# A change to a kernel

A Trainium2 kernel in raw Bass. Each change is traced through the code before it is run; then its result is given, and at the end why.

## The inputs

From the reference program:

~~~python
kernel_name = 'mk_adj_preln_d1_adj_r2_b2a7dd'
_drawn_inputs = setup_inputs
def setup_inputs(seed: int=0):
    np.random.seed(seed)
    _w = jnp.asarray
    def _rec_inputs():
        import jax
        import jax.numpy as jnp
        _gk = jax.random.key(seed)
        x = 7.22e-05 + 1 * jax.random.normal(jax.random.fold_in(_gk, 1), (4096, 512), jnp.float32)
        _a = jax.random.bernoulli(jax.random.fold_in(_gk, 2), 0.00195312, (4096, 4096))
        _a = jnp.logical_or(_a, jnp.swapaxes(_a, -1, -2))
        _a = jnp.logical_or(_a, jnp.eye(4096, dtype=bool))
        _af = _a.astype(jnp.float32)
        adj = _af
        return (x, adj)
    x, adj = _rec_inputs()
    def _L0_gnn_setup():
        import jax, jax.numpy as jnp
        import numpy as np
        N = 4096
        D = 512
        key = jax.random.key(seed)
        ks = jax.random.split(key, 13)
        w_scale = 1.0 / np.sqrt(D)
        inp = {'query': jax.random.normal(ks[0], (N, D), dtype=jnp.float32), 'key': jax.random.normal(ks[1], (N, D), dtype=jnp.float32), 'value': jax.random.normal(ks[2], (N, D), dtype=jnp.float32), 'adj_matrix': jax.random.randint(ks[3], (N, N), 0, 2).astype(jnp.float32), 'Wq': jax.random.normal(ks[4], (D, D), dtype=jnp.float32) * w_scale, 'bq': jax.random.normal(ks[5], (D,), dtype=jnp.float32) * 0.01, 'Wk': jax.random.normal(ks[6], (D, D), dtype=jnp.float32) * w_scale, 'bk': jax.random.normal(ks[7], (D,), dtype=jnp.float32) * 0.01, 'Wv': jax.random.normal(ks[8], (D, D), dtype=jnp.float32) * w_scale, 'bv': jax.random.normal(ks[9], (D,), dtype=jnp.float32) * 0.01, 'Wm': jax.random.normal(ks[10], (D, D), dtype=jnp.float32) * w_scale, 'bm': jax.random.normal(ks[11], (D,), dtype=jnp.float32) * 0.01}
        return inp
    _L0_gnn_all = _L0_gnn_setup()
    _L0_gnn_in = {k: v for k, v in _L0_gnn_all.items() if k in ('key', 'value', 'Wq', 'bq', 'Wk', 'bk', 'Wv', 'bv', 'Wm', 'bm')}
    del _L0_gnn_all
    return {'x': x, 'adj': adj, 'L0_gnn_key': _L0_gnn_in['key'], 'L0_gnn_value': _L0_gnn_in['value'], 'L0_gnn_Wq': _L0_gnn_in['Wq'], 'L0_gnn_bq': _L0_gnn_in['bq'], 'L0_gnn_Wk': _L0_gnn_in['Wk'], 'L0_gnn_bk': _L0_gnn_in['bk'], 'L0_gnn_Wv': _L0_gnn_in['Wv'], 'L0_gnn_bv': _L0_gnn_in['bv'], 'L0_gnn_Wm': _L0_gnn_in['Wm'], 'L0_gnn_bm': _L0_gnn_in['bm']}
def setup_inputs(seed=0):
    import zlib
    import numpy as np
    out = dict(_drawn_inputs(seed))
    spreads = {}
    factors = {'L0_gnn_bq': 64.0, 'L0_gnn_bk': 64.0, 'L0_gnn_bv': 6.089, 'L0_gnn_bm': 5.69}
    for name, (base, spread) in spreads.items():
        noise = np.random.default_rng([zlib.crc32(name.encode()), seed]).standard_normal(out[name].shape)
        drawn = base * np.exp(spread * noise) if base else spread * noise
        out[name] = jnp.asarray(drawn.astype(out[name].dtype))
    for name, factor in factors.items():
        out[name] = (out[name] * factor).astype(out[name].dtype)
    return out
~~~

## The kernel

This version passes the check below. Parts that the changes do not touch are left out, as marked.

~~~python
import concourse.bass as bass
from concourse import mybir
from contextlib import ExitStack
def adjacency_attention(nc, x, adj, key, value, Wq, bq, Wk, bk, Wv, bv, Wm, bm, out):
    fp32 = mybir.dt.float32
    fp16 = mybir.dt.float16
    bf16 = mybir.dt.bfloat16
    i32 = mybir.dt.int32
    ALU = mybir.AluOpType
    ACT = mybir.ActivationFunctionType
    X = mybir.AxisListType.X
    ABSMAX = bass.bass_isa.ReduceOp.absmax
    P = 128
    N, D = x.shape
    M = key.shape[0]
    ND = D // P
    CW = 512
    CM = CW // P
    NC = M // CW
    NB = N // P
    STEPS = NB * NC
    PASS = 2 * NC
    NPASS = STEPS // PASS
    LAG_T = 9
    LAG_V = 10
    NPAIR = NC // 2
    ADJ_SLOTS = 4
    EPS = 1e-5
    ROOT = float(N) ** 0.5
    TOP = 8192.0
    PSCALE = 16384.0
    EXPONENT = 0x7F800000
    assert ROOT == 64.0 and NC == 8 and N % (2 * P) == 0 and M % CW == 0 and D == 4 * P
    ctx = ExitStack()
    with ctx:
        def sb(name, shape, dt=fp32):
            return ctx.enter_context(nc.sbuf_tensor(name, shape, dt))
        def sem(name):
            return ctx.enter_context(nc.semaphore(name))
        Kbuf = sb("Kbuf", [P, NC * 2048])
        Vbuf = sb("Vbuf", [P, M // P * D])
        Zbuf = sb("Zbuf", [P, 2, NC * CW])
        adjb = sb("adjb", [P, ADJ_SLOTS, CW])
        A_sb = sb("A_sb", [P, 2, ND, D], fp16)
        B_sb = sb("B_sb", [P, 2, ND, D], fp16)
        xq = sb("xq", [P, D])
        ho = sb("ho", [P, 2, ND, P], fp16)
        osb = sb("osb", [P, D])
        xr = sb("xr", [P, D])
        qT = sb("qT", [P, 2, 2, ND, P], fp16)
        pT = sb("pT", [P, 2, 2, CM, P], fp16)
        drop = sb("drop", [P, CW])
        qbias = sb("qbias", [P, D])
        obias = sb("obias", [P, D])
        ident = sb("ident", [P, P])
        bqc = sb("bqc", [P, ND])
        bkc = sb("bkc", [P, ND])
        bvc = sb("bvc", [P, ND])
        wcol = sb("wcol", [P, ND + 1])
        wpair = sb("wpair", [P, ND, 2], fp16)
        ksum = sb("ksum", [P, NC])
# ... lines 62 to 73 left out
        rs = sb("rs", [P, 2, 4])
        unit = sb("unit", [P, 2])
        cmx = sb("cmx", [P, 2, NC])
        smx = sb("smx", [P, 2, 3])
        psums = sb("psums", [P, 2, NPAIR])
        rsum = sb("rsum", [P, 2])
        def bank(name):
            return ctx.enter_context(nc.psum_tensor(name, [P, 512], fp32))
        S = [bank("S0"), bank("S1")]
        T = [bank("T0"), bank("T1")]
        O = [bank("O0"), bank("O1")]
        M0, M1 = bank("M0"), bank("M1")
        z0, z1 = Zbuf[:, 0, :], Zbuf[:, 1, :]
        def weight(z, at):
            return z[:, at:at + ND * D].rearrange("p (k d) -> p k d", k=ND)
        Wq_sb, Wk_sb = weight(z0, 0), weight(z0, ND * D)
        Wv_sb = weight(z1, 0)
        Wm_sb = weight(B_sb[:, :, :, :].rearrange("p a k d -> p (a k d)").bitcast(fp32), 0)
        WmT = weight(z0, ND * D)
        bqrep = pT[:, :, :, :, :].rearrange("p a b m n -> p (a b m n)").bitcast(fp32)[:, 0:ND * P]\
            .rearrange("p (k n) -> p k n", k=ND)
        bvrep = osb[:, :].rearrange("p (k n) -> p k n", k=ND)
        START = [T[0], T[1], O[0], O[1]]
        FILLS = ["A"] * ND + ["Wm^T"] * ND + ["B"] * (ND - 1) + [0] * ND + ["B"] + [1] * ND + ["bias"]
        FIRST_KEYS = 2
        for g in range(FIRST_KEYS, NC):
            FILLS += [g] * ND
        ASIDE = {2 * ND + ND - 1 + ND: S[0], FILLS.index("bias"): S[1]}
        def bank_of(n):
            return ASIDE[n] if n in ASIDE else START[sum(k not in ASIDE for k in range(n)) % len(START)]
        def last_in_bank(n):
            return max((k for k in range(n) if bank_of(k) is bank_of(n)), default=None)
        def read_by_act(n):
            return FILLS[n] == "Wm^T"
        def reads(n, by_act):
            return sum(read_by_act(k) == by_act for k in range(n + 1))
        def last_fill(what):
            return max(n for n, f in enumerate(FILLS) if f == what)
        ACT_SQUARES = [4, 5, 6, 6]
        V_SQUARES = [1, 2, 3, 4, 5, 6, 8, 10]
        V_TILES = [0] * 8 + [4 * n for n in range(9)]
        V_FIRST = V_TILES.count(0) - 1
        HS = 512.0
        def k_stage(g):
            at = Kbuf[:, (g + 1) * 2048:(g + 2) * 2048] if g < NC - 1 else z1[:, 2048:4096]
            return at.rearrange("p (j d) -> p j d", j=CM)
        def k_pair(g, half, s):
            at = (g * 2 + half) * ND * CW + s * CW
            return Kbuf[:, :].bitcast(fp16)[:, at:at + CW]
        V_PARTS = [(g * CM, CM) for g in range(NC - 1)] + [(M // P - 4, 2), (M // P - 2, 1), (M // P - 1, 1)]
        def v_stage(j, n=1):
            if j >= M // P - 2:
                return (xr, osb)[j - (M // P - 2)][:, :]
            return Vbuf[:, (j + 2) * D:(j + 2 + n) * D]
        def v_pair(j, half):
            at = (2 * j + half) * D
            return Vbuf[:, :].bitcast(fp16)[:, at:at + D]
        def blk(ap, s):
            return ap[:, s * P:(s + 1) * P]
        w_in = [sem(f"w_in{k}") for k in range(ND)]
        m_in, wv_in, bm_in = sem("m_in"), sem("wv_in"), sem("bm_in")
        b_in = sem("b_in")
        k_in = [sem(f"k_in{g}") for g in range(NC)]
        v_in = [sem(f"v_in{g}") for g in range(len(V_PARTS))]
        x_in = sem("x_in")
        x2_in = sem("x2_in")
        adj_in = [sem(f"adj_in{s}") for s in range(ADJ_SLOTS)]
        stored = sem("stored")
        ident_ready = sem("ident_ready")
# ... lines 143 to 185 left out
        q_ready = sem("q_ready")
        scores_done = sem("scores_done")
        z1_ready = sem("z1_ready")
        abs_ready = sem("abs_ready")
        drop_ready = sem("drop_ready")
        cmax_ready = sem("cmax_ready")
        rowmax_ready = sem("rowmax_ready")
        smax_ready = sem("smax_ready")
        exp_done = sem("exp_done")
        pT_done = sem("pT_done")
        p_hi = sem("p_hi")
        p_lo = sem("p_lo")
        pv_done = sem("pv_done")
        rsum_ready = sem("rsum_ready")
        osb_ready = sem("osb_ready")
        oTp_done = sem("oTp_done")
        oT_ready = sem("oT_ready")
        outp_done = sem("outp_done")
        xr_ready = sem("xr_ready")
        res_ready = sem("res_ready")
        Q_SMALL = 10
        def wait(eng, s, v):
            if not (isinstance(v, int) and v <= 0):
                eng.wait_ge(s, v)
        class Step:
            def __init__(self, i, j):
                self.t, self.j, self.c, self.p = PASS * i + j, j, j % NC, (j // NC) % 2
                self.b = 2 * i + j // NC
                fixed = isinstance(i, int)
                t, b = (self.t, self.b) if fixed else (PASS + j, 2 + j // NC)
                late = fixed and i > 0
                self.has_scores = not late or t < STEPS
                self.has_max = t >= 1 and (not late or t - 1 < STEPS)
                self.has_T = t >= LAG_T and (not late or t - LAG_T < STEPS)
                self.has_V = t >= LAG_V and (not late or t - LAG_V < STEPS)
                self.has_prep = not late or b + 1 < NB
                self.has_exp = b >= 1 and (not late or b - 1 < NB)
                self.has_out = b >= 2 and (not late or b - 2 < NB)
                self.more_adj = not late or t + ADJ_SLOTS < STEPS
                self.more_x = not late or b + 2 < NB
                self.pair = NPAIR * 2 * i + (j - LAG_T) // 2
                self.adj_n = (PASS // ADJ_SLOTS) * i + j // ADJ_SLOTS
        def by_pool(j):
            return j % 4 == 3 and j > 3
        def in_pairs(eng, j):
            n = sum(by_pool(k) == by_pool(j) for k in range(j + 1))
            eng.wait_ge(v_ready2 if by_pool(j) else v_ready, n)
        LAST = LAG_V + 5
        FIRST = 2
        def run(engine, step):
            for i in range(FIRST):
                for j in range(PASS):
                    step(Step(i, j))
            with engine.Fori(FIRST, NPASS - 1) as i:
                for j in range(PASS):
                    step(Step(i, j))
            for j in range(PASS):
                step(Step(NPASS - 1, j))
            for j in range(LAST):
                step(Step(NPASS, j))
        block = ctx.enter_context(nc.Block())
        @block.sync
        def _(sp):
            def load_adj(b, c, slot):
                sp.dma_start(adjb[:, slot, :], adj[bass.ds(b * P, P), c * CW:(c + 1) * CW])\
                    .then_inc(adj_in[slot], 16)
            kv = key.rearrange("(g j p) d -> g p j d", p=P, j=CM)
            vv = value.rearrange("(j p) d -> p j d", p=P)
            wqv, wkv = [w.rearrange("(p k) d -> p k d", k=ND) for w in (Wq, Wk)]
            for k in range(ND):
                sp.dma_start(Wq_sb[:, k, :], wqv[:, k, :]).then_inc(w_in[k], 16)
                sp.dma_start(Wk_sb[:, k, :], wkv[:, k, :]).then_inc(w_in[k], 16)
            sp.dma_start(xq[:, :], x[0:P, :]).then_inc(x_in, 16)
            sp.dma_start(Wm_sb, Wm.rearrange("(k p) d -> p k d", p=P)).then_inc(m_in, 16)
            sp.dma_start(Wv_sb, Wv.rearrange("(p k) d -> p k d", k=ND)).then_inc(wv_in, 16)
            for g in range(NC):
                sp.dma_start(k_stage(g), kv[g, :, :, :]).then_inc(k_in[g], 16)
            for t in range(ADJ_SLOTS):
                load_adj(0, t, t)
            for g, (j, m) in enumerate(V_PARTS):
                if g == 4:
                    sp.wait_ge(qTp_done, 1)
                    sp.dma_start(xq[:, :], x[P:2 * P, :]).then_inc(x_in, 16)
                if g == len(V_PARTS) - 1:
                    sp.wait_ge(start_mm, last_fill("bias") + 1)
                sp.dma_start(v_stage(j, m).rearrange("p (j d) -> p j d", j=m), vv[:, j:j + m, :])\
                    .then_inc(v_in[g], 16)
            def step(s):
                if s.has_scores and s.more_adj:
                    wait(sp, z1_ready, s.t + 1)
                    load_adj(s.b + (s.c + ADJ_SLOTS) // NC, (s.c + ADJ_SLOTS) % NC, s.j % ADJ_SLOTS)
                if s.c == 0 and s.has_out:
                    o = s.b - 2
                    wait(sp, stored, 16 * o)
                    sp.dma_start(xr[:, :], x[bass.ds(o * P, P), :]).then_inc(x2_in, 16)
                if s.c == 6 and s.more_x:
                    wait(sp, qTp_done, s.b + 2)
                    sp.dma_start(xq[:, :], x[bass.ds((s.b + 2) * P, P), :]).then_inc(x_in, 16)
                if s.c == 7 and s.has_out:
                    o = s.b - 2
                    wait(sp, res_ready, o + 1)
                    sp.dma_start(out[bass.ds(o * P, P), :], xr[:, :]).then_inc(stored, 16)
            run(sp, step)
            sp.wait_ge(res_ready, NB)
            sp.dma_start(out[(NB - 1) * P:NB * P, :], xr[:, :]).then_inc(stored, 16)
            sp.wait_ge(stored, 16 * NB)
        @block.gpsimd
        def _(pool):
            pool.memset(mhalf[:, :], -0.5)
            pool.memset(half[:, :], 0.5)
            pool.memset(hscale[:, :], HS)
            pool.memset(eps[:, :], EPS)
            pool.memset(ident[:, :], 0.0).then_inc(ident_ready, 1)
            pool.wait_ge(ident_ready, 1)
            pool.affine_select(out=ident[:, :], in_=ident[:, :], compare_op=ALU.not_equal, fill=1.0,
                               base=0, pattern=[[-1, P]], channel_multiplier=1).then_inc(ident_ready, 1)
            def rstd_of(n):
                wait(pool, stats_ready, n)
                nc.gpsimd.tensor_tensor(rstd[:, 0:1], mv[:, 1:2], eps[:, :], ALU.add).then_inc(var_ready, 1)
                wait(pool, var_ready, n)
                nc.gpsimd.tensor_tensor(rstd[:, 1:2], rstd[:, 0:1], mhalf[:, :], ALU.pow).then_inc(root_ready, 1)
                wait(pool, root_ready, n)
                nc.gpsimd.tensor_tensor(rstd[:, 2:3], rstd[:, 1:2], hscale[:, :], ALU.mult).then_inc(rstd_ready, 1)
            rstd_of(1)
            def over_rows(dst, src, ready, done):
                wait(pool, *ready)
                nc.gpsimd.partition_all_reduce(dst, src, P, ABSMAX).then_inc(done, 1)
            over_rows(wmax[:, 1, 0:2], wmax[:, 0, 0:2], (wmax_ready, 1), wmax_all)
            over_rows(wst[:, 1:2], wst[:, 0:1], (w_small, 1), w_all)
            over_rows(wmax[:, 1, 2:4], wmax[:, 0, 2:4], (wmax_ready, 2), wmax_all)
            over_rows(kst[:, 2:3], kst[:, 0:1], (k_small, 1), k_root)
            pool.wait_ge(k_root, 1)
            nc.gpsimd.tensor_tensor(kst[:, 1:2], kst[:, 2:3], half[:, :], ALU.pow).then_inc(k_all, 1)
            def step(s):
                if s.c == 0 and s.has_prep:
                    rstd_of(s.b + 2)
                if isinstance(s.t, int) and s.t == V_FIRST - 1:
                    over_rows(vst[:, 2:3], vst[:, 0:1], (v_small, 1), v_root)
                    pool.wait_ge(v_root, 1)
                    nc.gpsimd.tensor_tensor(vst[:, 1:2], vst[:, 2:3], half[:, :], ALU.pow).then_inc(v_all, 1)
                if isinstance(s.t, int) and s.t < len(V_TILES) - 1:
                    for j in range(V_TILES[s.t], V_TILES[s.t + 1]):
                        if by_pool(j):
                            pool.wait_ge(v_hi, j + 1)
                            nc.gpsimd.tensor_scalar(v_stage(j), v_stage(j), vst[:, 4:5], None, ALU.mult).then_inc(v_scaled, 1)
                            pool.wait_ge(v_scaled, j // 4)
                            nc.gpsimd.tensor_tensor(v_pair(j, 1), v_stage(j), v_pair(j, 0), ALU.subtract)\
                                .then_inc(v_ready2, 1)
                if s.c == 2 and s.has_out:
                    wait(pool, x2_in, 16 * (s.b - 1))
                    nc.gpsimd.tensor_tensor(xr[:, :], xr[:, :], obias[:, :], ALU.add).then_inc(xr_ready, 1)
            run(pool, step)
        @block.tensor
        def _(pe):
            def split_product(ps, lhs, rhs, start, stop):
                nc.tensor.matmul(ps, lhs[0], rhs[0], start=start, stop=False)
                nc.tensor.matmul(ps, lhs[0], rhs[1], start=False, stop=False)
                return nc.tensor.matmul(ps, lhs[1], rhs[0], start=False, stop=stop)
            def transpose_x(n):
                wait(pe, xn_ready, n)
                wait(pe, q_ready, n - 1)
                for s in range(ND):
                    last = nc.tensor.transpose(blk(M0, s), blk(xq, s), ident[:, :])
                last.then_inc(xT_done, 1)
            def project_q(n, out_before):
                wait(pe, hT_ready, n)
                for h in range(2):
                    for s in range(ND):
                        nc.tensor.matmul(M0[:, 0:2], ho[:, h, s, :], wpair[:, s, :],
                                         start=(h == 0 and s == 0), stop=(h == 1 and s == ND - 1))
                wait(pe, res_ready, out_before)
                for s in range(ND):
                    last = split_product(M1[:, :], [ho[:, h, s, :] for h in range(2)],
                                         [A_sb[:, h, s, :] for h in range(2)], s == 0, s == ND - 1)
                last.then_inc(qp_done, 1)
            def transpose_q(n):
                wait(pe, q_scaled, n)
                for s in range(ND):
                    last = nc.tensor.transpose(blk(M0, s), blk(xq, s), ident[:, :])
                last.then_inc(qTp_done, 1)
            fill = 0
            def bank_of_next():
                before = last_in_bank(fill)
                if before is not None:
                    by_act = read_by_act(before)
                    pe.wait_ge(start_act if by_act else start_dve, reads(before, by_act))
                elif fill in ASIDE:
                    pe.wait_ge(aside_read, 2)
                return bank_of(fill)
            def filled(last):
                nonlocal fill
                last.then_inc(start_mm, 1)
                fill += 1
            for k in range(ND):
                pe.wait_ge(w_in[k], 32)
                for s in range(ND):
                    last = nc.tensor.matmul(START[s][:, :], Wq_sb[:, k, s * P:(s + 1) * P], Wk_sb[:, k, :],
                                            start=(k == 0), stop=(k == ND - 1))
                    if k == ND - 1:
                        filled(last)
            pe.wait_ge(reps_ready, 1)
            for k in range(ND):
                last = nc.tensor.matmul(S[0][:, :], bqrep[:, k, :], Wk_sb[:, k, :], start=(k == 0), stop=(k == ND - 1))
# ... lines 389 to 393 left out
            last.then_inc(aside_mm, 1)
            pe.wait_ge(ident_ready, 2)
            transpose_x(1)
            pe.wait_ge(m_in, 16)
            wmv = Wm_sb.rearrange("f s (e k) -> f s k e", k=ND)
            for k in range(ND):
# ... lines 400 to 402 left out
                filled(last)
            pe.wait_ge(start_dve, ND)
            pe.wait_ge(w_ready, 1)
            project_q(1, 0)
            pe.wait_ge(wv_in, 16)
            def product_b(s):
                ps = bank_of_next()
                if s == 0:
                    pe.wait_ge(start_act, ND)
                for k in range(ND):
                    last = nc.tensor.matmul(ps[:, :], Wv_sb[:, k, s * P:(s + 1) * P], WmT[:, k, :],
                                            start=(k == 0), stop=(k == ND - 1))
                filled(last)
            def transpose_key(g):
                pe.wait_ge(k_in[g], 16)
                for s in range(ND):
                    ps = bank_of_next()
                    for m in range(CM):
                        last = nc.tensor.transpose(blk(ps, m), k_stage(g)[:, m, s * P:(s + 1) * P], ident[:, :])
                    filled(last)
# ... lines 423 to 433 left out
            def step(s):
                if s.has_scores:
                    if s.c == 0:
                        wait(pe, q_ready, s.b + 1)
                    if isinstance(s.t, int) and s.t < NC:
                        n = last_fill(s.t)
                        if s.t < len(ASIDE):
                            n = max(n, sorted(ASIDE)[s.t])
                        pe.wait_ge(start_dve, reads(n, False))
                    wait(pe, z1_ready, s.t - 1)
                    for f in range(ND):
                        last = split_product(S[s.j % 2][:, :], [qT[:, s.p, h, f, :] for h in range(2)],
                                             [k_pair(s.c, h, f) for h in range(2)], f == 0, f == ND - 1)
                    last.then_inc(scores_done, 1)
                if isinstance(s.t, int) and s.t < NC - FIRST_KEYS:
                    transpose_key(s.t + FIRST_KEYS)
                if s.has_T:
                    ju = s.j - LAG_T
                    if ju % 2 == 0:
                        wait(pe, exp_done, s.pair + 1)
                    wait(pe, p_lo, s.t - LAG_T - 1)
                    probs = Zbuf[:, (ju // NC) % 2, (ju % NC) * CW:(ju % NC + 1) * CW]
                    for m in range(CM):
                        last = nc.tensor.transpose(blk(T[ju % 2], m), blk(probs, m), ident[:, :])
                    last.then_inc(pT_done, 1)
                if s.has_V:
                    jw = s.j - LAG_V
                    wait(pe, p_lo, s.t - LAG_V + 1)
                    if jw % NC == 0:
                        wait(pe, osb_ready, s.b - 2)
                    if isinstance(s.t, int) and s.t < LAG_V + NC:
                        for m in range(CM):
                            in_pairs(pe, (s.t - LAG_V) * CM + m)
                    for m in range(CM):
                        tile = (jw % NC) * CM + m
                        last = split_product(O[(jw // NC) % 2][:, :], [pT[:, jw % 2, h, m, :] for h in range(2)],
                                             [v_pair(tile, h) for h in range(2)],
                                             jw % NC == 0 and m == 0, jw % NC == NC - 1 and m == CM - 1)
                    last.then_inc(pv_done, 1)
                if s.c == 2 and s.has_prep:
                    transpose_x(s.b + 2)
                if s.c == 3 and s.has_prep:
                    project_q(s.b + 2, s.b - 2)
                if s.c == 4 and s.has_out:
                    o = s.b - 2
                    wait(pe, osb_ready, o + 1)
                    if s.has_prep:
                        wait(pe, q_small, Q_SMALL * (s.b + 1) + 1)
                    wait(pe, res_ready, o)
                    for f in range(ND):
                        last = nc.tensor.transpose(blk(M1, f), blk(osb, f), ident[:, :])
                    last.then_inc(oTp_done, 1)
                if s.c == 5 and s.has_prep:
                    transpose_q(s.b + 2)
                if s.c == 6 and s.has_out:
                    wait(pe, oT_ready, s.b - 1)
                    for f in range(ND):
                        last = split_product(M1[:, :], [ho[:, h, f, :] for h in range(2)],
                                             [B_sb[:, h, f, :] for h in range(2)], f == 0, f == ND - 1)
                    last.then_inc(outp_done, 1)
            run(pe, step)
        @block.scalar
        def _(act):
            act.dma_start(bqc[:, :], bq.rearrange("(p k) -> p k", k=ND)).then_inc(b_in, 16)
            act.dma_start(bkc[:, :], bk.rearrange("(p k) -> p k", k=ND)).then_inc(b_in, 16)
            act.dma_start(bvc[:, :], bv.rearrange("(p k) -> p k", k=ND)).then_inc(b_in, 16)
            act.dma_start(obias[:, :], bm.partition_broadcast(P)).then_inc(bm_in, 16)
            def h_T(n, out_before):
                wait(act, xT_done, n)
                wait(act, outp_done, out_before)
                nc.scalar.activation(ho[:, 0, :, :].rearrange("p s n -> p (s n)"), M0[:, :], ACT.Relu).then_inc(h_hi, 1)
            def q_high(n, p):
                wait(act, qTp_done, n)
                nc.scalar.activation(qT[:, p, 0, :, :].rearrange("p s n -> p (s n)"), M0[:, :], ACT.Copy).then_inc(q_hi, 1)
            fill = 0
            def high_of(dst, scale):
                nonlocal fill
                act.wait_ge(start_mm, fill + 1)
                nc.scalar.activation(dst, bank_of(fill)[:, :], ACT.Copy, scale=scale).then_inc(start_hi, 1)
                fill += 1
            def key_high(g):
                for s in range(ND):
                    high_of(k_pair(g, 0, s), kst[:, 4:5])
            def square_key(g):
                act.wait_ge(k_in[g], 16)
                if g > 0:
                    act.wait_ge(k_sum, g)
                scrap = Kbuf[:, 0:2048].bitcast(bf16)[:, 0:CM * D]
                nc.scalar.activation(scrap, k_stage(g).rearrange("p j d -> p (j d)"), ACT.Square,
                                     accum_out=ksum[:, g:g + 1]).then_inc(k_sum, 1)
            act.wait_ge(a_small, 5)
            for s in range(ND):
                high_of(A_sb[:, 0, s, :], ast[:, 4:5])
            act.wait_ge(aside_mm, 1)
            nc.scalar.activation(qbias[:, :], S[0][:, :], ACT.Copy).then_inc(aside_read, 1)
            square_key(0)
            act.wait_ge(aside_mm, 2)
            nc.scalar.activation(wcol[:, :], S[1][:, 0:ND + 1], ACT.Copy, scale=1.0 / ROOT).then_inc(aside_read, 1)
            h_T(1, 0)
            for k in range(ND):
                act.wait_ge(start_mm, fill + 1)
                nc.scalar.activation(WmT[:, k, :], bank_of(fill)[:, :], ACT.Copy).then_inc(start_act, 1)
                fill += 1
            for g in range(1, ACT_SQUARES[0]):
                square_key(g)
            act.wait_ge(b_small, 5)
            for s in range(ND - 1):
                high_of(B_sb[:, 0, s, :], bst[:, 4:5])
                if s == 1:
                    q_high(1, 0)
                for g in range(ACT_SQUARES[s], ACT_SQUARES[s + 1]):
                    square_key(g)
            act.wait_ge(k_small, 5)
            key_high(0)
            high_of(B_sb[:, 0, ND - 1, :], bst[:, 4:5])
            key_high(1)
            fill += 1
            def square_value(g):
                j, m = V_PARTS[g]
                act.wait_ge(v_in[g], 16)
                if g > 0:
                    act.wait_ge(v_sum, g)
                else:
                    act.wait_ge(k_sum2, NC - ACT_SQUARES[-1])
                scrap = pT[:, :, :, :, :].rearrange("p a b m n -> p (a b m n)").bitcast(bf16)[:, 0:m * D]
                nc.scalar.activation(scrap, v_stage(j, m), ACT.Square, accum_out=vsum[:, g:g + 1]).then_inc(v_sum, 1)
            def value_high(j):
                if j == 0:
                    act.wait_ge(v_small, 5)
                if j >= 2:
                    in_pairs(act, j - 2)
                nc.scalar.activation(v_pair(j, 0), v_stage(j), ACT.Copy, scale=vst[:, 4:5]).then_inc(v_hi, 1)
            for g in range(V_SQUARES[0]):
                square_value(g)
            def step(s):
                if s.has_T:
                    ju = s.j - LAG_T
                    wait(act, pT_done, s.t - LAG_T + 1)
                    wait(act, pv_done, s.t - LAG_T - 1)
                    nc.scalar.activation(pT[:, ju % 2, 0, :, :].rearrange("p m n -> p (m n)"), T[ju % 2][:, :],
                                         ACT.Copy, scale=PSCALE).then_inc(p_hi, 1)
                if isinstance(s.t, int) and s.t < NC - FIRST_KEYS:
                    key_high(s.t + FIRST_KEYS)
                if s.has_scores:
                    wait(act, z1_ready, s.t + 1)
                    wait(act, cmax_ready, s.t)
                    nc.scalar.activation(drop[:, :], Zbuf[:, s.p, s.c * CW:(s.c + 1) * CW], ACT.Abs).then_inc(abs_ready, 1)
                if s.c % 2 == 0 and s.has_exp:
                    k, pp = s.c // 2, 1 - s.p
                    if k == 0:
                        wait(act, smax_ready, 2 * s.b)
                    at = Zbuf[:, pp, 2 * k * CW:2 * (k + 1) * CW]
                    nc.scalar.activation(at, at, ACT.Exp, bias=smx[:, pp, 1:2], scale=smx[:, pp, 2:3],
                                         accum_out=psums[:, pp, k:k + 1]).then_inc(exp_done, 1)
                if isinstance(s.t, int) and s.t < len(V_TILES) - 1:
                    for j in range(V_TILES[s.t], V_TILES[s.t + 1]):
                        value_high(j)
                if s.c == 2 and s.has_prep:
                    h_T(s.b + 2, s.b - 2)
                if s.c == 4 and s.has_out:
                    wait(act, oTp_done, s.b - 1)
                    if s.has_prep:
                        wait(act, qp_done, s.b + 2)
                    nc.scalar.activation(ho[:, 0, :, :].rearrange("p s n -> p (s n)"), M1[:, :], ACT.Copy).then_inc(oT_hi, 1)
                if s.c == 5 and s.has_prep:
                    q_high(s.b + 2, 1 - s.p)
                if isinstance(s.t, int) and s.t < len(V_SQUARES) - 1:
                    for g in range(V_SQUARES[s.t], V_SQUARES[s.t + 1]):
                        square_value(g)
            run(act, step)
        @block.vector
        def _(dve):
            def row_stats(n):
                wait(dve, x_in, 16 * n)
                nc.vector.bn_stats(bn[:, :], xq[:, :]).then_inc(bn_ready, 1)
            def mean_var():
                nc.vector.bn_aggr(mv[:, :], bn[:, :]).then_inc(stats_ready, 1)
            def normalise(n):
                wait(dve, rstd_ready, n)
                nc.vector.tensor_scalar(xq[:, :], xq[:, :], mv[:, 0:1], rstd[:, 2:3], ALU.subtract, ALU.mult)\
                    .then_inc(xn_ready, 1)
            def row_scales(n):
                first = Q_SMALL * (n - 1)
                wait(dve, qp_done, n)
                nc.vector.scalar_tensor_tensor(out=xq[:, :], in0=M1[:, :], scalar=ast[:, 5:6], in1=qbias[:, :],
                                               op0=ALU.mult, op1=ALU.add).then_inc(q_small, 1)
                wait(dve, q_small, first + 1)
                nc.vector.tensor_reduce(qst[:, 0:1], xq[:, :], X, ALU.max, apply_absolute_value=True).then_inc(q_small, 1)
# ... lines 622 to 625 left out
                nc.vector.tensor_scalar(qst[:, 5:6], qst[:, 4:5], wst[:, 5:6], wcol[:, ND:ND + 1],
                                        ALU.mult, ALU.add).then_inc(q_small, 1)
                wait(dve, q_small, first + 4)
                nc.vector.tensor_scalar(qst[:, 2:3].bitcast(i32), qst[:, 1:2].bitcast(i32), EXPONENT, None,
# ... lines 630 to 632 left out
                wait(dve, q_small, first + 7)
                nc.vector.tensor_scalar(xq[:, :], xq[:, :], qst[:, 3:4], TOP, ALU.mult, ALU.mult).then_inc(q_scaled, 1)
            def row_units(n, p):
                first = Q_SMALL * (n - 1)
                wait(dve, q_small, first + 7)
                nc.vector.tensor_scalar(unit[:, p:p + 1], qst[:, 2:3], kunit, None, ALU.mult).then_inc(q_small, 1)
                nc.vector.tensor_scalar(rs[:, p, 0:1], qst[:, 3:4], kper, None, ALU.mult).then_inc(q_small, 1)
                wait(dve, q_small, first + 9)
                nc.vector.tensor_scalar(rs[:, p, 3:4], qst[:, 5:6], rs[:, p, 0:1], None, ALU.mult)
                nc.vector.tensor_scalar(rs[:, p, 1:2], rs[:, p, 0:1], 1e-5, None, ALU.mult)
                nc.vector.tensor_scalar(rs[:, p, 2:3], rs[:, p, 0:1], -1e9, None, ALU.mult).then_inc(q_small, 1)
            def h_low(n):
                wait(dve, h_hi, n)
                nc.vector.scalar_tensor_tensor(out=ho[:, 1, :, :].rearrange("p s n -> p (s n)"), in0=M0[:, :], scalar=0.0,
                                               in1=ho[:, 0, :, :].rearrange("p s n -> p (s n)"),
                                               op0=ALU.max, op1=ALU.subtract).then_inc(hT_ready, 1)
            def oT_low(n):
                wait(dve, oT_hi, n)
                nc.vector.tensor_tensor(ho[:, 1, :, :].rearrange("p s n -> p (s n)"), M1[:, :],
                                        ho[:, 0, :, :].rearrange("p s n -> p (s n)"), ALU.subtract).then_inc(oT_ready, 1)
            def q_low(n, p):
                wait(dve, q_hi, n)
                nc.vector.tensor_tensor(qT[:, p, 1, :, :].rearrange("p s n -> p (s n)"), M0[:, :],
                                        qT[:, p, 0, :, :].rearrange("p s n -> p (s n)"), ALU.subtract).then_inc(q_ready, 1)
# ... lines 657 to 667 left out
            def scale_of(st, chain, least, top, unit_of):
                nc.vector.tensor_scalar_max(st[:, 0:1], st[:, 1:2], least).then_inc(chain, 1)
                dve.wait_ge(chain, 2)
                nc.vector.tensor_scalar(st[:, 2:3].bitcast(i32), st[:, 0:1].bitcast(i32), EXPONENT, None,
                                        ALU.bitwise_and).then_inc(chain, 1)
                dve.wait_ge(chain, 3)
                nc.vector.reciprocal(st[:, 3:4], st[:, 2:3]).then_inc(chain, 1)
                nc.vector.tensor_scalar(st[:, 5:6], st[:, 2:3], unit_of, None, ALU.mult)
                dve.wait_ge(chain, 4)
                nc.vector.tensor_scalar(st[:, 4:5], st[:, 3:4], top, None, ALU.mult)
                nc.vector.tensor_scalar(st[:, 6:7], st[:, 3:4], 1.0 / unit_of, None, ALU.mult).then_inc(chain, 1)
            fill = 0
            def low_of(high, low, scale):
                nonlocal fill
                dve.wait_ge(start_hi, sum(f not in ("Wm^T", "bias") for f in FILLS[:fill + 1]))
                nc.vector.scalar_tensor_tensor(out=low, in0=bank_of(fill)[:, :], scalar=scale, in1=high,
                                               op0=ALU.mult, op1=ALU.subtract).then_inc(start_dve, 1)
                fill += 1
            def largest(at, weights):
                for n, w in enumerate(weights):
                    last = nc.vector.tensor_reduce(wmax[:, 0, at + n:at + n + 1], w.rearrange("p k d -> p (k d)"), X,
                                                   ALU.max, apply_absolute_value=True)
                last.then_inc(wmax_ready, 1)
            def scale_of_product(st, chain, at, n, unit_of):
                dve.wait_ge(wmax_all, n)
                nc.vector.tensor_tensor(st[:, 1:2], wmax[:, 1, at:at + 1], wmax[:, 1, at + 1:at + 2], ALU.mult)\
                    .then_inc(chain, 1)
                dve.wait_ge(chain, 1)
                scale_of(st, chain, 2.0 ** -40, 2 * TOP / D, unit_of)
# ... lines 697 to 706 left out
            dve.wait_ge(w_small, 5)
            nc.vector.tensor_scalar(wpair[:, :, 0], wcol[:, 0:ND], wst[:, 4:5], None, ALU.mult).then_inc(w_hi, 1)
            dve.wait_ge(w_hi, 1)
            nc.vector.scalar_tensor_tensor(out=wpair[:, :, 1], in0=wcol[:, 0:ND], scalar=wst[:, 4:5], in1=wpair[:, :, 0],
                                           op0=ALU.mult, op1=ALU.subtract).then_inc(w_ready, 1)
            h_low(1)
            dve.wait_ge(m_in, 16)
# ... lines 714 to 717 left out
            def square_key(g):
                dve.wait_ge(k_in[g], 16)
                dve.wait_ge(aside_mm, 2)
                if k2 := g - ACT_SQUARES[-1]:
                    dve.wait_ge(k_sum2, k2)
                rows = k_stage(g).rearrange("p j d -> p (j d)")
                scrap = pT[:, :, :, :, :].rearrange("p a b m n -> p (a b m n)").bitcast(bf16)[:, 0:CM * D]
                nc.vector.tensor_tensor_reduce(out=scrap, in0=rows, in1=rows, scale=1.0, scalar=0.0, op0=ALU.mult,
                                               op1=ALU.add, accum_out=ksum[:, g:g + 1]).then_inc(k_sum2, 1)
            def key_low(g):
                for s in range(ND):
                    low_of(k_pair(g, 0, s), k_pair(g, 1, s), kscale)
            row_scales(1)
            def low_b(s):
                low_of(B_sb[:, 0, s, :], B_sb[:, 1, s, :], bst[:, 4:5])
# ... lines 733 to 750 left out
            fill += 1
            def step(s):
                r = s.p
                z = Zbuf[:, r, s.c * CW:(s.c + 1) * CW]
                if s.has_scores:
                    if s.c == 0:
                        wait(dve, q_small, Q_SMALL * (s.b + 1))
                    wait(dve, scores_done, s.t + 1)
                    wait(dve, adj_in[s.j % ADJ_SLOTS], 16 * (s.adj_n + 1))
                    wait(dve, pT_done, s.t - PASS + 1)
                    wait(dve, drop_ready, s.t)
                    nc.vector.scalar_tensor_tensor(out=z, in0=S[s.j % 2][:, :], scalar=rs[:, r, 3:4],
                                                   in1=adjb[:, s.j % ADJ_SLOTS, :], op0=ALU.add, op1=ALU.mult)\
                        .then_inc(z1_ready, 1)
                if s.has_max:
                    if not s.has_scores:
                        wait(dve, drop_ready, s.t)
                    q, c = (s.j - 1) // NC % 2, (s.j - 1) % NC
                    last = Zbuf[:, q, c * CW:(c + 1) * CW]
# ... lines 770 to 772 left out
                    if s.c == 0:
                        wait(dve, cmax_ready, s.t)
                        nc.vector.tensor_reduce(smx[:, q, 0:1], cmx[:, q, :], X, ALU.max).then_inc(rowmax_ready, 1)
                        wait(dve, exp_done, NPAIR * (s.b - 2))
                        nc.vector.tensor_copy(smx[:, q, 2:3], unit[:, q:q + 1]).then_inc(smax_ready, 1)
                        wait(dve, rowmax_ready, s.b)
                        nc.vector.tensor_scalar(smx[:, q, 1:2], smx[:, q, 0:1], unit[:, q:q + 1], -1.0,
                                                ALU.mult, ALU.mult).then_inc(smax_ready, 1)
                if s.c == 0 and s.has_prep:
                    row_stats(s.b + 2)
                if s.has_T:
                    ju = s.j - LAG_T
                    wait(dve, p_hi, s.t - LAG_T + 1)
                    nc.vector.scalar_tensor_tensor(out=pT[:, ju % 2, 1, :, :].rearrange("p m n -> p (m n)"),
                                                   in0=T[ju % 2][:, :], scalar=PSCALE,
                                                   in1=pT[:, ju % 2, 0, :, :].rearrange("p m n -> p (m n)"),
                                                   op0=ALU.mult, op1=ALU.subtract).then_inc(p_lo, 1)
                if isinstance(s.t, int) and s.t < NC - FIRST_KEYS:
                    key_low(s.t + FIRST_KEYS)
                if s.has_scores:
                    wait(dve, abs_ready, s.t + 1)
                    if s.c == 0 and s.has_prep:
                        wait(dve, bn_ready, s.b + 2)
                    nc.vector.tensor_scalar(drop[:, :], drop[:, :], rs[:, r, 1:2], rs[:, r, 2:3], ALU.is_lt, ALU.mult)\
                        .then_inc(drop_ready, 1)
                if isinstance(s.t, int) and s.t == V_FIRST:
                    dve.wait_ge(v_all, 1)
                    scale_of(vst, v_small, 2.0 ** -40, 2 * TOP, 1.0 / (2 * TOP))
                    dve.wait_ge(v_small, 5)
                    nc.vector.tensor_tensor(ounit[:, :], vst[:, 5:6], bst[:, 5:6], ALU.mult).then_inc(ounit_ready, 1)
                if isinstance(s.t, int) and s.t < len(V_TILES) - 1:
                    for j in range(V_TILES[s.t], V_TILES[s.t + 1]):
# ... lines 805 to 808 left out
                                .then_inc(v_ready, 1)
                if isinstance(s.t, int):
                    if s.t == V_FIRST - 1:
                        dve.wait_ge(v_sum, len(V_PARTS))
                        nc.vector.tensor_reduce(vst[:, 0:1], vsum[:, :], X, ALU.max).then_inc(v_small, 1)
                if s.c == 0 and s.has_prep:
                    mean_var()
                if s.c == 1 and s.has_prep:
                    normalise(s.b + 2)
                if s.c == 1 and s.has_out:
                    o, q = s.b - 2, s.p
                    wait(dve, exp_done, NPAIR * (o + 1))
                    nc.vector.tensor_reduce(rsum[:, 0:1], psums[:, q, :], X, ALU.add).then_inc(rsum_ready, 1)
                    wait(dve, rsum_ready, 2 * o + 1)
                    nc.vector.reciprocal(rsum[:, 1:2], rsum[:, 0:1]).then_inc(rsum_ready, 1)
                    wait(dve, rsum_ready, 2 * o + 2)
                    wait(dve, pv_done, NC * (o + 1))
                    wait(dve, oTp_done, o)
                    nc.vector.tensor_scalar(osb[:, :], O[q][:, :], rsum[:, 1:2], 1.0 / PSCALE, ALU.mult, ALU.mult)\
# ... lines 828 to 837 left out
                if s.c == 6 and s.has_out:
# ... lines 839 to 842 left out
                    nc.vector.scalar_tensor_tensor(out=xr[:, :], in0=M1[:, :], scalar=ounit[:, :], in1=xr[:, :],
                                                   op0=ALU.mult, op1=ALU.add).then_inc(res_ready, 1)
            run(dve, step)
_INS = ["x", "adj", "L0_gnn_key", "L0_gnn_value", "L0_gnn_Wq", "L0_gnn_bq", "L0_gnn_Wk", "L0_gnn_bk",
        "L0_gnn_Wv", "L0_gnn_bv", "L0_gnn_Wm", "L0_gnn_bm"]
_OUTS = [((4096, 512), "float32")]
def kernel(**inputs):
# ... lines 850 to 855 left out
    for name in _INS:
        a = _np.ascontiguousarray(inputs[name])
        arrays[f"in_{name}_dram"] = a
        args.append(nc.dram_tensor(f"in_{name}_dram", a.shape, _mybir.dt.from_np(a.dtype), kind="ExternalInput").ap())
    for i, (shape, dtype) in enumerate(_OUTS):
        dt = _mybir.dt.from_np(_np.dtype(dtype))
        args.append(nc.dram_tensor(f"out_{i}_dram", shape, dt, kind="ExternalOutput").ap())
# ... lines 863 to 866 left out
~~~

## The check

Each version is built for the chip and then run in the instruction-level simulator with its race detector on. The run must end, and the outputs must be finite and agree with the reference within bounds. A version can fail by a data race, a semaphore race, a deadlock, NaN or inf, wrong values, a read of memory that it has not written, or a refusal by the build. The simulator fills memory that was never written with NaN and refuses most reads of bytes that still belong to an earlier tile.

## Change 1, to the kernel above

~~~diff
--- before.py
+++ after.py
@@ -21,10 +21,10 @@
     STEPS = NB * NC
     PASS = 2 * NC
     NPASS = STEPS // PASS
-    LAG_T = 9
-    LAG_V = 10
+    LAG_P = 9
+    LAG_V = 11
     NPAIR = NC // 2
-    ADJ_SLOTS = 4
+    ADJ_SLOTS = 2
     EPS = 1e-5
     ROOT = float(N) ** 0.5
     TOP = 8192.0
@@ -49,6 +49,7 @@
         xr = sb("xr", [P, D])
         qT = sb("qT", [P, 2, 2, ND, P], fp16)
         pT = sb("pT", [P, 2, 2, CM, P], fp16)
+        ph = sb("ph", [P, 2, 2, CW], fp16)
         drop = sb("drop", [P, CW])
         qbias = sb("qbias", [P, D])
         obias = sb("obias", [P, D])
@@ -80,7 +81,7 @@
         def bank(name):
             return ctx.enter_context(nc.psum_tensor(name, [P, 512], fp32))
         S = [bank("S0"), bank("S1")]
-        T = [bank("T0"), bank("T1")]
+        W = [bank("W0"), bank("W1")]
         O = [bank("O0"), bank("O1")]
         M0, M1 = bank("M0"), bank("M1")
         z0, z1 = Zbuf[:, 0, :], Zbuf[:, 1, :]
@@ -93,7 +94,7 @@
         bqrep = pT[:, :, :, :, :].rearrange("p a b m n -> p (a b m n)").bitcast(fp32)[:, 0:ND * P]\
             .rearrange("p (k n) -> p k n", k=ND)
         bvrep = osb[:, :].rearrange("p (k n) -> p k n", k=ND)
-        START = [T[0], T[1], O[0], O[1]]
+        START = [W[0], W[1], O[0], O[1]]
         FILLS = ["A"] * ND + ["Wm^T"] * ND + ["B"] * (ND - 1) + [0] * ND + ["B"] + [1] * ND + ["bias"]
         FIRST_KEYS = 2
         for g in range(FIRST_KEYS, NC):
@@ -128,6 +129,8 @@
         def v_pair(j, half):
             at = (2 * j + half) * D
             return Vbuf[:, :].bitcast(fp16)[:, at:at + D]
+        def probs_of(u):
+            return Zbuf[:, (u // NC) % 2, (u % NC) * CW:(u % NC + 1) * CW]
         def blk(ap, s):
             return ap[:, s * P:(s + 1) * P]
         w_in = [sem(f"w_in{k}") for k in range(ND)]
@@ -192,7 +195,7 @@
         rowmax_ready = sem("rowmax_ready")
         smax_ready = sem("smax_ready")
         exp_done = sem("exp_done")
-        pT_done = sem("pT_done")
+        pT_in = [sem(f"pT_in{s}") for s in range(2)]
         p_hi = sem("p_hi")
         p_lo = sem("p_lo")
         pv_done = sem("pv_done")
@@ -207,6 +210,8 @@
         def wait(eng, s, v):
             if not (isinstance(v, int) and v <= 0):
                 eng.wait_ge(s, v)
+        def held(eng, v):
+            return v if isinstance(v, int) else eng.snap(v)
         class Step:
             def __init__(self, i, j):
                 self.t, self.j, self.c, self.p = PASS * i + j, j, j % NC, (j // NC) % 2
@@ -216,14 +221,15 @@
                 late = fixed and i > 0
                 self.has_scores = not late or t < STEPS
                 self.has_max = t >= 1 and (not late or t - 1 < STEPS)
-                self.has_T = t >= LAG_T and (not late or t - LAG_T < STEPS)
+                self.has_P = t >= LAG_P and (not late or t - LAG_P < STEPS)
                 self.has_V = t >= LAG_V and (not late or t - LAG_V < STEPS)
                 self.has_prep = not late or b + 1 < NB
                 self.has_exp = b >= 1 and (not late or b - 1 < NB)
                 self.has_out = b >= 2 and (not late or b - 2 < NB)
                 self.more_adj = not late or t + ADJ_SLOTS < STEPS
                 self.more_x = not late or b + 2 < NB
-                self.pair = NPAIR * 2 * i + (j - LAG_T) // 2
+                self.pair = NPAIR * 2 * i + (j - LAG_P) // 2
+                self.v_turn = PASS // 2 * i + (j - LAG_V) // 2
                 self.adj_n = (PASS // ADJ_SLOTS) * i + j // ADJ_SLOTS
         def by_pool(j):
             return j % 4 == 3 and j > 3
@@ -274,6 +280,14 @@
                 if s.has_scores and s.more_adj:
                     wait(sp, z1_ready, s.t + 1)
                     load_adj(s.b + (s.c + ADJ_SLOTS) // NC, (s.c + ADJ_SLOTS) % NC, s.j % ADJ_SLOTS)
+                if s.has_P:
+                    u = s.j - LAG_P
+                    split, taken = held(sp, s.t - LAG_P + 1), held(sp, s.t - LAG_P - 1)
+                    sp.wait_ge(ident_ready, 2)
+                    wait(sp, p_lo, split)
+                    wait(sp, pv_done, taken)
+                    sp.dma_start_transpose(pT[:, u % 2, :, :, :].rearrange("p h m n -> p (h m) n"),
+                                           ph[:, u % 2, :, :].rearrange("p h n -> p (h n)")).then_inc(pT_in[u % 2], 16)
                 if s.c == 0 and s.has_out:
                     o = s.b - 2
                     wait(sp, stored, 16 * o)
@@ -447,18 +461,9 @@
                     last.then_inc(scores_done, 1)
                 if isinstance(s.t, int) and s.t < NC - FIRST_KEYS:
                     transpose_key(s.t + FIRST_KEYS)
-                if s.has_T:
-                    ju = s.j - LAG_T
-                    if ju % 2 == 0:
-                        wait(pe, exp_done, s.pair + 1)
-                    wait(pe, p_lo, s.t - LAG_T - 1)
-                    probs = Zbuf[:, (ju // NC) % 2, (ju % NC) * CW:(ju % NC + 1) * CW]
-                    for m in range(CM):
-                        last = nc.tensor.transpose(blk(T[ju % 2], m), blk(probs, m), ident[:, :])
-                    last.then_inc(pT_done, 1)
                 if s.has_V:
                     jw = s.j - LAG_V
-                    wait(pe, p_lo, s.t - LAG_V + 1)
+                    wait(pe, pT_in[jw % 2], 16 * (s.v_turn + 1))
                     if jw % NC == 0:
                         wait(pe, osb_ready, s.b - 2)
                     if isinstance(s.t, int) and s.t < LAG_V + NC:
@@ -566,12 +571,12 @@
             for g in range(V_SQUARES[0]):
                 square_value(g)
             def step(s):
-                if s.has_T:
-                    ju = s.j - LAG_T
-                    wait(act, pT_done, s.t - LAG_T + 1)
-                    wait(act, pv_done, s.t - LAG_T - 1)
-                    nc.scalar.activation(pT[:, ju % 2, 0, :, :].rearrange("p m n -> p (m n)"), T[ju % 2][:, :],
-                                         ACT.Copy, scale=PSCALE).then_inc(p_hi, 1)
+                if s.has_P:
+                    u = s.j - LAG_P
+                    if u % 2 == 0:
+                        wait(act, exp_done, s.pair + 1)
+                    wait(act, pT_in[u % 2], 16 * s.pair)
+                    nc.scalar.activation(ph[:, u % 2, 0, :], probs_of(u), ACT.Copy, scale=PSCALE).then_inc(p_hi, 1)
                 if isinstance(s.t, int) and s.t < NC - FIRST_KEYS:
                     key_high(s.t + FIRST_KEYS)
                 if s.has_scores:
@@ -757,7 +762,7 @@
                         wait(dve, q_small, Q_SMALL * (s.b + 1))
                     wait(dve, scores_done, s.t + 1)
                     wait(dve, adj_in[s.j % ADJ_SLOTS], 16 * (s.adj_n + 1))
-                    wait(dve, pT_done, s.t - PASS + 1)
+                    wait(dve, p_lo, s.t - PASS + 1)
                     wait(dve, drop_ready, s.t)
                     nc.vector.scalar_tensor_tensor(out=z, in0=S[s.j % 2][:, :], scalar=rs[:, r, 3:4],
                                                    in1=adjb[:, s.j % ADJ_SLOTS, :], op0=ALU.add, op1=ALU.mult)\
@@ -780,13 +785,11 @@
                                                 ALU.mult, ALU.mult).then_inc(smax_ready, 1)
                 if s.c == 0 and s.has_prep:
                     row_stats(s.b + 2)
-                if s.has_T:
-                    ju = s.j - LAG_T
-                    wait(dve, p_hi, s.t - LAG_T + 1)
-                    nc.vector.scalar_tensor_tensor(out=pT[:, ju % 2, 1, :, :].rearrange("p m n -> p (m n)"),
-                                                   in0=T[ju % 2][:, :], scalar=PSCALE,
-                                                   in1=pT[:, ju % 2, 0, :, :].rearrange("p m n -> p (m n)"),
-                                                   op0=ALU.mult, op1=ALU.subtract).then_inc(p_lo, 1)
+                if s.has_P:
+                    u = s.j - LAG_P
+                    wait(dve, p_hi, s.t - LAG_P + 1)
+                    nc.vector.scalar_tensor_tensor(out=ph[:, u % 2, 1, :], in0=probs_of(u), scalar=PSCALE,
+                                                   in1=ph[:, u % 2, 0, :], op0=ALU.mult, op1=ALU.subtract).then_inc(p_lo, 1)
                 if isinstance(s.t, int) and s.t < NC - FIRST_KEYS:
                     key_low(s.t + FIRST_KEYS)
                 if s.has_scores:
@@ -815,7 +818,7 @@
                     mean_var()
                 if s.c == 1 and s.has_prep:
                     normalise(s.b + 2)
-                if s.c == 1 and s.has_out:
+                if s.c == 3 and s.has_out:
                     o, q = s.b - 2, s.p
                     wait(dve, exp_done, NPAIR * (o + 1))
                     nc.vector.tensor_reduce(rsum[:, 0:1], psums[:, q, :], X, ALU.add).then_inc(rsum_ready, 1)
~~~

### Trace

1. The hunks in order.
- Constants: `LAG_T` becomes `LAG_P = 9`, `LAG_V` goes 10 to 11, `ADJ_SLOTS` 4 to 2.
- New SBUF buffer `ph` [P,2,2,512] fp16, 4096 bytes per partition; `adjb` shrinks from 8192 to 4096 bytes.
- PSUM banks T0/T1 renamed W0/W1, used in `START` only.
- `probs_of(u)` names a Zbuf slice; `pT_done` is replaced by `pT_in[0..1]`; `held` snaps register expressions.
- `Step`: `has_P`, `pair` with LAG_P, new `v_turn`.
- SP: a DMA transpose from `ph` to `pT`, per step.
- PE: probability transposes removed; PV waits on `pT_in`.
- ACT: `ph` high half from Zbuf. DVE: low half from Zbuf; z1 waits `p_lo`; the rsum/osb block moves from c==1 to c==3.

2. Space. `ph` adds 4096 bytes, `adjb` gives back 2*512*4 = 4096. Net zero. Semaphores: three removed (`pT_done` and two of `adj_in`), two added.

3. `ADJ_SLOTS = 2`. The initial loads cover t=0,1. At step t SP waits `z1_ready >= t+1`, then loads t+2 into slot `j%2`. z1 at t read slot t%2, so the slot is free. The block index is `s.b + (s.c+2)//8`: c=6 gives b+1, chunk 0. Right. DVE waits `adj_in[j%2] >= 16*(8*i + j//2 + 1)`: t=0 needs 16, t=2 needs 32, t=16 needs 144, the ninth load of slot 0. Right. Is there one load in flight per slot? The load for t+2 follows z1 of t, which waited for the earlier load of that slot. Yes. Initial loads are `range(ADJ_SLOTS)`, so the count agrees.

4. Transpose semantics. Source `ph[:, u%2]` is [128, 1024] fp16, free index h*512+m*128+n. Destination is [P, (h m)=8, n=128]. Per 128-column block b=h*4+m the result should be dst[f, b, p] = src[p, b*128+f]. The old PE transpose gave pT[f, h, m, p] = probs[p, m*128+f], and matmul takes `pT[:, jw%2, h, m, :]` as lhsT. This is the mapping a blocked transpose gives. As a 2-D transpose the output is [1024,128], folded to 128 partitions with block middle index; the three-dimensional output has that shape. Does `dst` merge `h m`? pT strides are h: CM*P, m: P, so it merges. Dtype 2 bytes, partitions a multiple of 16, destination SBUF, issued from SP: the Trainium skill's DMA page allows these for the X-bar. Whether the builder accepts this exact shape is not printed; SBUF to SBUF transposes are listed by that page.

5. Are there two transposing streams? Only SP issues transposes; ACT DMAs are plain. The hazard in the skill is across streams. No remote writes or collectives exist. Plain DMAs beside a transpose need nothing.

6. Ordering of `ph`. ACT at u writes `ph[u%2,0]` after `pT_in[u%2] >= 16*s.pair`, pair = 8*i + (j-9)//2. With u=t-9, u//2 equals pair: i=0, j=9 gives 0; j=11 gives 1; i=1, j=0 gives 8 + (-9)//2 = 8-5 = 3, where u=7, 7//2=3. Good. Slot parity `u%2` with u=-9 gives 1 in Python, and t=16 gives u=7, parity 1. Good. So before writing u, all transposes of earlier same-slot u are complete: reading done. DVE low half follows `p_hi >= u+1`, which follows the same wait. Is DVE's write to `ph[u%2,1]` therefore ordered after the transpose of u-2? Through p_hi, yes.

7. The transpose itself. SP waits `p_lo >= u+1` and `pv_done >= u-1`: PV of u-2 is done, so pT slot u%2 is free. `p_lo` implies p_hi finished. `held` snaps for register i. In the fixed parts, `wait` skips v<=0. Are two in flight on one semaphore? Transpose u+2 needs p_lo u+3, via p_hi u+3, via pT_in[u%2] full. No.

8. PE. `pT_in[jw%2] >= 16*(v_turn+1)`, v_turn = 8*i + (j-11)//2; w=t-11. t=11: 16. t=16: 8-3... (16-11)=5, i=1,j=0: 8 + (-11)//2 = 8-6 = 2; 5//2=2. Good. Parity -11%2=1, 5%2=1. Good.

9. PV indices: jw//NC %2 with jw=-11: -2 %2 = 0; w=5 lies in block 0, bank O[0]. `jw%NC` = 5. j=3: jw=-8, -1%2=1, w=8, block 1. Good. At jw%NC==0 the wait is `osb_ready >= s.b-2`: w block start at c=3. For t=19, s.b=2, w=8, block 1: needs 0. t=27, b=3, block 2: needs osb_ready >= 1, meaning block 0 read from O[0]. Good. The last w of block 0 is 7 at t=18, c=2, s.b=2; the osb block at c==3, s.b=2, waits `pv_done >= 8`.

10. Does the osb move meet PE c==4, which waits `osb_ready >= o+1`? DVE at c=3 issues before c==4. DVE at c==3, t=19 waits pv_done 8, from PE t=18, which needs transpose u=7, issued by SP at its t=16. It waits p_lo 8, DVE at t=16. No circle. psums for slot q: exp of the next same-parity block overwrites `psums[:, pp, k]` and previously osb at c==1 read it. Block o=s.b-2 uses psums[p of o]; exp at step block s.b writes pp = 1-s.p, block s.b-1. Block o's slot is next written at block s.b+1, c=0. ACT there waits `smax_ready >= 2*(s.b+1)`, incremented by DVE at c=0 of that block, after the c==3 reduce in DVE order. Different semaphores, yet DVE's rsum chain waits `rsum_ready`, so the reduce completed.

11. Is SP's queue in order with deadlock? SP step t: load_adj waits z1 t+1, then the transpose waits p_lo u+1, pv_done u-1. DVE at t: z1, max, then p_lo(u), waiting p_hi(u) from ACT at start of t, waiting pT_in for u-2 (SP t-2). ACT order at t: P first, then abs. DVE z1(t) needs `drop_ready t`, `scores_done t+1`, `p_lo >= t-15` (u=t-16 done, at step t-7). PE at t: scores waits z1 t-1, then PV w=t-11 waits pT_in of u=t-11, SP step t-2, whose pv_done need is t-12 (u-1 with u=t-11), so PV of t-13. Fine. Adj load for t+2 is issued at SP step t before the transpose at t; SP step t+1's load waits z1(t+1), needing adj of t+1 issued at SP t-1. Fine. SP c==0 wait `stored 16*o` follows c==7 store. c==7 waits res_ready o+1, DVE c==6 of the same block: this blocks SP's transposes of the next step until then. DVE c=6 needs outp_done from PE c=6, itself after PV at c=6, w=t-11 with transposes issued two steps earlier. No need of SP t. DVE c=7 p_lo needs pT_in from SP c=5. Fine. c==6 waits qTp_done s.b+2 from PE c=5. Fine.

12. Startup. SP reaches step 0 after the V loads, whose last waits `start_mm` bias; z1 of t=2 needs adj t=2, as before needed t=4; SP in step 0 comes after that. Does start_mm bias depend on DVE step 2? PE fills up to the bias precede its run. V parts at osb/xr are before the steps. Scrap in pT: ACT `square_value` writes pT through V_SQUARES, ending at t=6, g up to 9; then the transpose writes pT at t=9 on SP. Ordering: ACT's p_hi at t=9 comes after ACT's squares, and DVE waits `v_sum >= len(V_PARTS)` at V_FIRST-1=6, before p_lo. So SP's p_lo wait covers ACT's scrap. DVE's square_key scraps are waited through `k_sum2` by ACT's first square_value and by later code left out. Covered.

13. Exp and Zbuf. ACT reads `probs_of(u)` at even u after `exp_done >= pair+1`; odd u follows in order, its pair already done. exp is issued on ACT at even c: pair k at c=2k; u=t-9 even at odd c: u=0 at t=9, c=1, exp k=0 at t=8. Good. DVE reads after p_hi. Rewrite of Zbuf by z1 at t waits `p_lo >= t-15`: u=t-16 read by DVE and, before that, ACT. Good. DVE's own read is ordered by that semaphore.

14. Operands: DVE reads SBUF fp32 and fp16, all start partition 0. PSUM W now used in start fills only; the first use of T by transposes vanishes, lightening waits.

15. Tail. LAST = LAG_V+5 = 16, so Step(NPASS, j) runs j=0..15. Final PV w=511 is at t=522, j=10, c=2, b=65 in units of block 64+1. osb for the last block o=63 needs s.b=65, j=11, c=3; out at j=14; c==7 at j=15. With LAST=16, j=15 runs, storing o=63 at c==7, `res_ready >= 64`. After `run`, SP stores block NB-1 again and waits `stored >= 16*NB`. In the passing code LAST=15 meant j up to 14: the final store came after. Now there are two stores of the last block: stored reaches 16*65, and the wait is `16*NB`, which the first store and part of the second can meet.

16. Does `has_out` close j=15? `late` holds for i=NPASS: b=2*32+1=65, b-2=63 < 64, so has_out is true and s.c==7 is true. Both DMAs write `out` rows 4032..4095 from `xr` with only `res_ready >= 64` between, already met. The Trainium skill's DMA page says two DMAs on one queue are not ordered. Two writes to the same DRAM bytes without order: a write-write race, though of equal values. The wait `stored >= 16*64` is likewise met by mixed increments of two DMAs in flight.

17. Weighing. Synchronisation of the new pipeline holds, with the DMA transpose's legality the riskiest build point. The duplicate final store is on every schedule: `LAST = LAG_V + 5` grew with LAG_V while the closing store stayed. The race detector is expected to meet the second DRAM write first, with the mixed `stored` wait behind it. Forecast: data race.

Verdict before the run: it fails with a data race (chance of passing: 14 in 100).

### Result

The version failed with a data race.

~~~text
RaceCondition: Single-core race (core 0)
WRITE(out_0_dram) without proper synchronization with prior op WRITE(out_0_dram) that updates stored to 512, but this WRITE only waited on stored >= 496. Both are SDMA packets (numbered per (queue, engine) ring, over the whole run, in the order their producers registered them): prior is packets on HWDGE queue of SP (qSPDynamicHW) engines 0,1,2,3,4,5,6,7,8,9,10,11,12,13,14,15 (#635 on engine 0); current is packets on HWDGE queue of SP (qSPDynamicHW) engines 0,1,2,3,4,5,6,7,8,9,10,11,12,13,14,15 (#636 on engine 0): same ring (engine 0), but no packet from #635 up to (not including) #636 carries  [cut]
Prior Instruction I-677 :  SP DMACopy wait:S[res_ready]>=32 out=[dt.float32@out_0_dram_set+2031616:[[512, 128], [1, 512]]] in=[dt.float32@xr_set:[[512, 128], [1, 512]]] queue=qSPDynamicHW mode=Copy oob_is_err=True cce_op=AluOpType.bypass single_packet=False ant_dge_precooked=True  update:S[stored]+=16
Current Instruction I-679 :  SP DMACopy wait:S[res_ready]>=32 out=[dt.float32@out_0_dram_set+2031616:[[512, 128], [1, 512]]] in=[dt.float32@xr_set:[[512, 128], [1, 512]]] queue=qSPDynamicHW mode=Copy oob_is_err=True cce_op=AluOpType.bypass single_packet=False ant_dge_precooked=True  update:S[stored]+=16
~~~

## Trying a fix

Steps 15 and 16 found it: I-677 is the store at `s.c == 7` of j=15, I-679 the closing store. With `NB` 32, `res_ready` 32 admits both; only `stored` 496 was waited. `LAST` must be 15 again, ending after j=14, where the last `res_ready` increment occurs.

~~~diff
--- before.py
+++ after.py
@@ -237,5 +237,5 @@
             n = sum(by_pool(k) == by_pool(j) for k in range(j + 1))
             eng.wait_ge(v_ready2 if by_pool(j) else v_ready, n)
-        LAST = LAG_V + 5
+        LAST = LAG_V + 4
         FIRST = 2
         def run(engine, step):
~~~

The tail ends at j=14, so block 31 is stored only after `run` and `stored` ends at 512. The last PV is at j=10, the `osb` read at j=11, its transposes at j=12 and the residual at j=14, so no needed step is lost. The race was met at the very end, so earlier ordering seems sound. What stays open is the output comparison, which the race hid, chiefly the layout written by the DMA transpose. Chance of passing: 88 in 100.

The patched version passed the check.

The run confirms that a tail ending at j=14 leaves one store of block 31, and that the outputs agree; the patched version was not run on a chip. The patch cures the fault and gives up no overlap or part of the change. "`LAST` must be 15 again" is too strong: with 16, the closing `res_ready` wait and store could have been removed instead. The constant 4 still fits only this `LAG_V`.

## Why change 1 failed

The rule: two DMA writes to the same bytes, issued from SP, need a wait that proves the first one's full completion, since DMAs on one queue are not ordered in their writes; it comes from the Trainium skill's page on DMA. Before the change `LAG_V` of 10 ended the tail before the guarded store at `s.c == 7`, so the closing store was block 31's only one.

On a chip both stores carry the same bytes from an unchanged `xr`, so the double write is harmless. However, 32 increments are outstanding past 496, and the skill warns that two DMAs sharing a semaphore can fill a count early. The final wait could pass with rows not landed (not run).

The trace in hindsight. The forecast was right. Steps 15 and 16 decided it: the tail gained j = 15 while the closing store stayed.

Several of their numbers are false, as NB is 32, not 64. Step 15's "w=511 is at t=522" and "b=65" should be w=255, t=266, b=33; o=63, "res_ready >= 64" and "16*65" should be 31, 32 and 16*33. Step 16's "rows 4032..4095" is 3968..4095, "b=2*32+1" is 2*16+1, "b-2=63 < 64" is 31 < 32, and "16*64" is 16*32. Step 12's "V_FIRST-1=6" is 7, since `V_TILES` holds nine zeros; the order still holds.

Step 12's close on later `k_sum2` waits rested on left-out lines. The build doubt over the transpose is settled for this build, and its layout by the outputs that agree. The mixed `stored` wait, the second fault, is absent from the patched version.

To carry over. When a change lengthens a pipeline lag that also sets the number of tail steps, recount which guarded stores the tail now reaches, and check that the hand-written closing store is not issued a second time.
